# A change to a kernel

A Trainium2 kernel in raw Bass. Each change is traced through the code before it is run; then its result is given, and at the end why.

## The inputs

From the reference program:

~~~python
kernel_name = 'mk_seq_postln_d1_jaxref_r4_b829c3'
~~~

The reference program's inputs, by name, type and shape:

~~~text
L0_attn_x: float32 [8, 512, 256]
L0_attn_norm1_w: float32 [256]
L0_attn_norm1_b: float32 [256]
L0_attn_gate_w: float32 [256, 512]
L0_attn_gate_b: float32 [512]
L0_attn_state_w: float32 [256, 256]
L0_attn_state_b: float32 [256]
L0_attn_out_w: float32 [256, 256]
L0_attn_out_b: float32 [256]
L0_attn_norm2_w: float32 [256]
L0_attn_norm2_b: float32 [256]
L0_attn_mlp_w1: float32 [256, 1024]
L0_attn_mlp_b1: float32 [1024]
L0_attn_mlp_w2: float32 [1024, 256]
L0_attn_mlp_b2: float32 [256]
L0_ffn_ln_gamma: float32 [256]
L0_ffn_ln_beta: float32 [256]
L0_ffn_abel_w: float32 [256, 256]
L0_ffn_abel_b: float32 [256]
L0_ffn_moe_gate_w: float32 [256, 8]
L0_ffn_moe_gate_b: float32 [8]
L0_ffn_ew1: float32 [8, 256, 512]
L0_ffn_eb1: float32 [8, 512]
L0_ffn_ew2: float32 [8, 512, 256]
L0_ffn_eb2: float32 [8, 256]
L0_ffn_gens: float32 [3, 256, 256]
L0_ffn_gc_w: float32 [512, 1]
L0_ffn_gc_b: float32 [1]
~~~

## The kernel

This version passes the check below. Parts that the changes do not touch are left out, as marked.

~~~python
import concourse.bass as bass
from concourse import mybir
from contextlib import ExitStack
F32 = mybir.dt.float32
BF16 = mybir.dt.bfloat16
I32 = mybir.dt.int32
U32 = mybir.dt.uint32
ALU = mybir.AluOpType
ACT = mybir.ActivationFunctionType
AX = mybir.AxisListType
P = 128
BATCHES, TOKENS, D = 8, 512, 256
KC = D // P
TT = TOKENS // P
# ... lines 15 to 17 left out
NE, FE = 8, 512
FC = FE // P
# ... lines 20 to 64 left out
def phase_a(nc, t, kept, scratch, added):
# ... lines 66 to 71 left out
    with ctx:
# ... lines 73 to 141 left out
        st3, mv3 = sb("st3", [P, TT, 6]), sb("mv3", [P, TT, 2])
# ... lines 143 to 198 left out
        bank = [pb(f"bank{k}", [P, 512]) for k in range(8)]
        def token_pair(k):
            return bank[k][:, :].rearrange("p (t d) -> p t d", t=2)
# ... lines 202 to 207 left out
        st3_r, mv3_r, ve3_r, rs3_r, z4_r = [sem(n) for n in ("st3_r", "mv3_r", "ve3_r", "rs3_r", "z4_r")]
# ... lines 209 to 222 left out
        m_done, hf_r, h_head, h_tail, o_done, v_r = [sem(n) for n in (
            "m_done", "hf_r", "h_head", "h_tail", "o_done", "v_r")]
# ... lines 225 to 227 left out
        z4T_done, z4T_head, z4T_tail, ab_done, gelu_r, part_r, abx_r = [sem(n) for n in (
            "z4T_done", "z4T_head", "z4T_tail", "ab_done", "gelu_r", "part_r", "abx_r")]
        lg_r, picked_r, rank_done, pos_r, first_r, home_r, seen_r, route_r = [sem(n) for n in (
            "lg_r", "picked_r", "rank_done", "pos_r", "first_r", "home_r", "seen_r", "route_r")]
# ... lines 232 to 240 left out
        fill_r, zs_filled, tile_row_r = sem("fill_r"), sem("zs_filled"), sem("tile_row_r")
        raw_in = [sem(f"raw_in{k}") for k in range(RAW)]
        w1_head, w1_tail, fold_done, w2_head, w2_tail = [sem(n) for n in (
            "w1_head", "w1_tail", "fold_done", "w2_head", "w2_tail")]
        late_in, plus_one, turn_r, eb_done, eb_r, eb_out, eb_in = [sem(n) for n in (
            "late_in", "plus_one", "turn_r", "eb_done", "eb_r", "eb_out", "eb_in")]
        LAST = BATCHES - 1
        LAG = 2
        def fold_bank(m):
            return bank[(2, 0, 1, 4)[m] if m < 4 else (0, 1, 5, 4)[m % 4] if m < 4 * FC else (6, 7, 0, 1, 5, 4)[(m - 4 * FC) % 6]]
        def gate_bank(i, c):
            return bank[6 + c % 2 if i == 0 else c]
        def size_bank(i):
# ... lines 254 to 259 stand in the diff
        BUSY_BEFORE_TILES = 9
        def mat(k):
            return bank[k][:, :].rearrange("p (c d) -> p c d", c=KC)
        block = ctx.enter_context(nc.Block())
        @block.sync
        def _(sp):
            def load_x(i, par):
                wait(sp, z1_r, TT * (i - 1))
                sp.dma_start(x_in[:, par], t["x"][i].rearrange("(t p) d -> p t d", p=P)).then_inc(x_loaded, 16)
            def lay_biases(i, par):
                wait(sp, x1_r, 2 * i)
                sp.dma_start(x_ob[:, :, :], row4("out_b_row")).then_inc(ob_set, 16)
                wait(sp, v_r, 2 * (i - 1))
                sp.dma_start(x_res[:, par], row4("mlp_b2_row")).then_inc(b2_set, 16)
            def row4(name):
                return t[name].rearrange("p (a d) -> p a d", a=1).to_broadcast([P, TT, D])
# ... lines 276 to 310 left out
            def load_raw(n):
                if n >= RAW:
# ... lines 313 to 315 left out
                    else:
                        sp.wait_ge(fold_done, FC * (e + 1))
                elif n >= RAW - 2:
# ... lines 319 to 322 left out
            for i in range(BATCHES):
# ... lines 324 to 333 left out
                if i == 3:
                    sp.wait_ge(eb_out, 16)
                    sp.dma_start(ebias[:, :], eb_dram[:, :].rearrange("(a e) d -> a (e d)", a=1)
                                 .to_broadcast([P, NE * DG])).then_inc(eb_in, 16)
# ... lines 338 to 349 left out
            sp.wait_ge(v_r, 2 * BATCHES)
# ... lines 351 to 358 left out
        def _(pool):
# ... lines 360 to 370 left out
            def rstd(mv, ve_r, rs, rs_r, mv_r, b):
                pool.wait_ge(mv_r, TT * b + TT)
                nc.gpsimd.tensor_tensor(rs[:, :], mv[:, :, 1], eps_t[:, :], ALU.add).then_inc(ve_r, 1)
# ... lines 374 to 396 left out
                                    base=0, pattern=[[1, P]], channel_multiplier=-1).then_inc(const_r, 1)
            def rstd3(j):
                pool.wait_ge(ve3_r, 2 * j + 2)
                nc.gpsimd.tensor_tensor(rs3[:, :, :].rearrange("p a t -> p (a t)"),
                                        ve3[:, :, :].rearrange("p a t -> p (a t)"), neg_half[:, :], ALU.pow)\
                    .then_inc(rs3_r, 1)
            def add_x(i, par):
                src = t["x"][i].rearrange("(t p) d -> p t d", p=P)
                pool.wait_ge(ob_set, 16 * i + 16)
                nc.gpsimd.dma_start(x_ob[:, :, :], src, accum_op=ALU.add).then_inc(xob_r, 16)
                pool.wait_ge(b2_set, 16 * i + 16)
                nc.gpsimd.dma_start(x_res[:, par], src, accum_op=ALU.add).then_inc(xb2_r, 16)
            def add_x1(j, par):
# ... lines 410 to 416 stand in the diff
                nc.gpsimd.iota(rows[:, j % 2, :, HOME:HOME + 1].bitcast(I32), [[P, TT], [0, 1]], base=j * TOKENS,
                               channel_multiplier=1).then_inc(home_r, 1)
                pool.wait_ge(home_r, j + 1)
                pool.wait_ge(first_r, j + 1)
                pool.wait_ge(weight_r, 2 * j + 2)
                pool.wait_ge(z4_r, TT * j + TT)
                pool.wait_ge(pos_r, j + 1)
                for r in range(2):
                    for n in range(TT):
                        nc.gpsimd.indirect_dma_start(
# ... lines 427 to 434 stand in the diff
                if i > 0:
                    add_x1(i - 1, 1 - i % 2)
                add_x(i, i % 2)
                rstd(mv2, ve2_r, rs2, rs2_r, mv2_r, i)
                if i > 0:
                    rstd3(i - 1)
# ... lines 441 to 447 stand in the diff
        @block.scalar
        def _(act):
            def weight_heads(ns):
                for n in ns:
                    tile, _, k, width = weights[n]
                    act.wait_ge(w_in[n % 2], 16 * (n // 2) + 16)
                    nc.scalar.activation(tile[:, 0],
                                         staged[:, n % 2, 0:k * width].rearrange("p (k n) -> p k n", k=k),
                                         ACT.Copy).then_inc(w_head, 1)
            def turned_copy(n, s):
                act.wait_ge(turned, n + 1)
                nc.scalar.activation(aT[:, s], mat(s), ACT.Copy).then_inc(aT_r, 1)
            def norm1(i):
                for c in range(KC):
# ... lines 462 to 464 left out
                    nc.scalar.activation(xn[:, c], bank[6 + c if i == 0 else c][:, :], ACT.Identity,
# ... lines 466 to 473 left out
            def late_copies(ns):
                for n in ns:
# ... lines 476 to 510 left out
            def norm2(j):
                for c in range(KC):
                    act.wait_ge(z2T_done, 2 * j + c + 1)
                    wait(act, xn2_tail, j)
                    nc.scalar.activation(xn2[:, c], bank[5 + c][:, :], ACT.Identity, bias=n2b[:, c:c + 1],
# ... lines 516 to 527 left out
            def w2_heads(ms):
                for m in ms:
                    act.wait_ge(fold_done, m + 1)
                    nc.scalar.activation(w2_s[:, 0, m * DG:(m + 1) * DG], fold_bank(m)[:, 0:DG], ACT.Copy)\
                        .then_inc(w2_head, 1)
            def gap_exps(j):
                act.wait_ge(gap_r, j + 1)
                at = slice(j * TT, (j + 1) * TT)
                nc.scalar.activation(td[:, at], td[:, at], ACT.Exp).then_inc(gap_exp, 1)
            def decays(i):
                nc.scalar.preload_act_table_set("natural_log_exp_and_others")
# ... lines 539 to 542 left out
                if i >= LAG:
                    gap_exps(i - LAG)
# ... lines 545 to 547 left out
            def gelus(j, ks):
                for k in ks:
                    act.wait_ge(m_done, HC * j + k + 1)
                    wait(act, h_tail, HC * j + k + 1 - HR)
                    nc.scalar.activation(hf[:, k % HR], bank[5 + (2 + k) % 3][:, :], ACT.Gelu,
# ... lines 553 to 560 left out
            def z4_heads(j):
                wait(act, ab_done, TT * j)
                for c in range(KC):
                    act.wait_ge(z4T_done, KC * j + c + 1)
                    nc.scalar.activation(z4T_s[:, c], bank[turn_banks(j)[c]][:, :], ACT.Copy).then_inc(z4T_head, 1)
            def branch_gelus(j):
# ... lines 567 to 569 left out
                for n in range(TT):
                    act.wait_ge(ab_done, TT * j + n + 1)
                    nc.scalar.activation(abel[j % 2][:, n, 0:D], branch_bank(j, n)[:, 0:D], ACT.Gelu).then_inc(gelu_r, 1)
# ... lines 573 to 606 left out
                    norm1(i + 1)
                if i == 0:
                    late_copies((3,))
                    weight_heads((3,))
                    late_copies((4,))
                    weight_heads((4,))
                    late_copies(range(5, LATE))
            w1_heads(range(0, 5))
            w2_heads((0, 1))
            norm2(LAST)
            w2_heads((2, 3))
            gelus(LAST, range(0, 2))
            z4_heads(LAST - 1)
            gelus(LAST, range(2, HC))
# ... lines 621 to 636 stand in the diff
            act.wait_ge(xe_r, KC)
            nc.scalar.activation(xe_s[:, 0, 0:KC], xe[:, 0], ACT.Copy).then_inc(xe_head, 1)
        @block.vector
        def _(dve):
            links = [0]
            def mark(*ins):
                for i in ins:
                    i.then_inc(route_r, 1)
                links[0] += len(ins)
            def after_mark():
                dve.wait_ge(route_r, links[0])
            def link(*ins):
                mark(*ins)
                after_mark()
            def absolute_rows(m, n):
                nc.vector.tensor_reduce(rows_sum[:, n], m.rearrange("p g k n -> p (g k) n"), AX.X, ALU.add,
                                        apply_absolute_value=True).then_inc(norm_r, 1)
                dve.wait_ge(norm_r, 2 * n + 1)
                nc.vector.reduce_max(norm[:, n:n + 1], rows_sum[:, n], AX.X).then_inc(norm_r, 1)
            def weight_tails(ns):
                for n in ns:
                    tile, name, k, width = weights[n]
                    src = staged[:, n % 2, 0:k * width].rearrange("p (k n) -> p k n", k=k)
                    if name == "state_w":
                        dve.wait_ge(w_in[n % 2], 16 * (n // 2) + 16)
                        nc.vector.reduce_sum(mean_col[:, :], src, AX.X).then_inc(mean_done, 1)
                    dve.wait_ge(w_head, n + 1)
                    nc.vector.tensor_tensor(tile[:, 1], src, tile[:, 0], ALU.subtract).then_inc(w_tail, 1)
# ... lines 665 to 672 stand in the diff
            def normalise(dst, src, mv, rs, done):
                for n in range(TT):
                    nc.vector.tensor_scalar(dst[:, n], src[:, n], mv[:, n, 0:1], rs[:, n:n + 1],
                                            ALU.subtract, ALU.mult).then_inc(done, 1)
            def split(dst, src, head, tail, b):
                nc.vector.tensor_copy(dst[:, 0], src).then_inc(head, 1)
                dve.wait_ge(head, b + 1)
                nc.vector.tensor_tensor(dst[:, 1], src, dst[:, 0], ALU.subtract).then_inc(tail, 1)
            def norm1_stats(i, par):
                dve.wait_ge(x_loaded, 16 * i + 16)
                wait(dve, rs1_r, i)
                stats(x_in[:, par], st1, st1_r, mv1, mv1_r, i)
            def norm1_rows(i, par):
# ... lines 686 to 763 left out
            nc.vector.tensor_scalar(mean_full[:, :, :],
                                    mean_col[:, :].rearrange("p (k a) -> p k a", a=1).to_broadcast([P, KC, P]),
# ... lines 766 to 777 left out
            def late_updates(ns):
                for n in ns:
# ... lines 780 to 804 left out
            def turned_biases():
                dve.wait_ge(eb_done, 1)
                nc.vector.tensor_copy(eb2[:, :], bank[4][0:NE, 0:DG]).then_inc(eb_r, 1)
            def w1_tails(es):
                for e in es:
                    at = slice(e * (KC * FE), (e + 1) * (KC * FE))
                    dve.wait_ge(w1_head, e + 1)
                    nc.vector.tensor_tensor(w1_s[:, 1, at], raw[ring_place("ew1", e) % RAW], w1_s[:, 0, at], ALU.subtract)\
                        .then_inc(w1_tail, 1)
            def w2_tails(ms):
                for m in ms:
                    at = slice(m * DG, (m + 1) * DG)
                    dve.wait_ge(w2_head, m + 1)
                    nc.vector.tensor_tensor(w2_s[:, 1, at], fold_bank(m)[:, 0:DG], w2_s[:, 0, at], ALU.subtract)\
                        .then_inc(w2_tail, 1)
            def token_weights():
# ... lines 821 to 828 left out
                nc.vector.tensor_tensor(tok_b[:, :], tok_b[:, :], bank[4][0:1, 0:TW], ALU.add).then_inc(bias_r, 1)
# ... lines 830 to 865 left out
            def scans(i, j):
                for c in range(KC):
# ... lines 868 to 870 left out
                    nc.vector.scalar_tensor_tensor(u[:, c], bank[c][:, :], state_b[:, c:c + 1], delta[:, :],
                                                   ALU.add, ALU.mult).then_inc(u_r, 1)
                for c in range(KC):
# ... lines 874 to 876 left out
                    nc.vector.scalar_tensor_tensor(q[:, c], bank[2 + c][:, :], state_b[:, c:c + 1], u[:, c],
# ... lines 878 to 887 left out
                    late_updates((0,))
                for c in range(KC):
                    dve.wait_ge(y_head, 2 * i + c + 1)
                    nc.vector.tensor_tensor(y_s[:, 1, c], y[:, c], y_s[:, 0, c], ALU.subtract).then_inc(y_tail, 1)
                if j >= 0:
                    dots(j)
            def branch_sum(j, par, h):
                dve.wait_ge(xres_r, 16 * j + 16)
                dve.wait_ge(o_done, 2 * j + h + 1)
                wait(dve, z4_r, TT * j)
                wait(dve, abx_r, TT * j)
                nc.vector.tensor_tensor(v[:, 2 * h:2 * h + 2], token_pair(6 + h), x_res[:, par, 2 * h:2 * h + 2],
                                        ALU.add).then_inc(v_r, 1)
# ... lines 901 to 906 stand in the diff
                nc.vector.tensor_scalar(ve3[:, 1], mv3[:, :, 1], 1.0 + EPS, EPS * EPS, ALU.mult, ALU.add)\
                    .then_inc(ve3_r, 1)
            def norm3_rows(j):
                wait(dve, sent[j % 2], 16 * 2 * TT * (j // 2))
                wait(dve, z4T_done, KC * (j - 1))
                dve.wait_ge(rs3_r, j + 1)
                normalise(rows[:, j % 2, :, 0:D], v, mv3, rs3[:, 1], z4_r)
            def z4_tails(j):
                for c in range(KC):
# ... lines 916 to 924 stand in the diff
                    nc.vector.tensor_tensor(logits[:, n], logits[:, n], branch_bank(j, n)[:, TW:TW + NE], ALU.add)\
                        .then_inc(lg_r, 1)
            def tops(j):
                dve.wait_ge(lg_r, 2 * TT * j + 2 * TT)
                mark(*[nc.vector.max(top[:, n], logits[:, n]) for n in range(TT)])
            def top_indices(j):
                after_mark()
                mark(*[nc.vector.max_index(topi[:, n], top[:, n], logits[:, n]) for n in range(TT)])
            def top_floats(j):
                after_mark()
                wait(dve, sent[j % 2], 16 * 2 * TT * (j // 2))
                nc.vector.tensor_copy(rows[:, j % 2, :, FIRST:FIRST + 1].bitcast(I32),
                                      topi[:, :, 0:1]).then_inc(first_r, 1)
# ... lines 938 to 940 left out
            def one_hots(j):
                after_mark()
                mark(*[nc.vector.tensor_tensor(
                    oh[:, r, j % 2 * TT:j % 2 * TT + TT],
                    iota8[:, :].rearrange("p (a e) -> p a e", a=1).to_broadcast([P, TT, NE]),
                    topf[:, r].rearrange("p (n a) -> p n a", a=1).to_broadcast([P, TT, NE]), ALU.is_equal)
                    for r in range(2)])
            def picks(j):
                after_mark()
                wait(dve, rank_done, j)
                nc.vector.tensor_tensor(picked[:, :, :], oh[:, 0, j % 2 * TT:j % 2 * TT + TT], oh[:, 1, j % 2 * TT:j % 2 * TT + TT],
                                        ALU.add).then_inc(picked_r, 1)
            def count_on(j):
                dve.wait_ge(picked_r, j + 1)
                mark(nc.vector.reduce_sum(picked_sum[:, :], picked[:, :, :].rearrange("p n e -> p e n"), AX.X))
                after_mark()
                wait(dve, rank_done, j)
                nc.vector.tensor_tensor(seen[:, (j + 1) % 2], seen[:, j % 2], picked_sum[:, :], ALU.add)\
                    .then_inc(seen_r, 1)
            def places(j):
# ... lines 961 to 967 stand in the diff
                nc.vector.tensor_copy(pos[:, :, j * TT:(j + 1) * TT], posf[:, :, :]).then_inc(pos_r, 1)
            def dots(j, ns=range(TT)):
                wait(dve, part_r, TT * j)
                for n in ns:
                    dve.wait_ge(gelu_r, TT * j + n + 1)
                    nc.vector.scalar_tensor_tensor(scrap[:, n], abel[j % 2][:, n, 0:D], -1.0, gc1_row[:, :], ALU.mult,
                                                   ALU.mult, accum_out=abel[j % 2][:, n, D:DG]).then_inc(part_r, 1)
            def weigh(j):
                at = slice(j * TT, (j + 1) * TT)
                def tag(c):
                    return rows[:, j % 2, :, c]
                dve.wait_ge(gap_exp, j + 1)
                link(nc.vector.tensor_scalar(wv[:, :], td[:, at], 1.0, None, ALU.add))
# ... lines 981 to 985 left out
            def sums(j, ns=range(TT)):
                wait(dve, abx_stored, 16 * j)
                for n in ns:
                    nc.vector.scalar_tensor_tensor(abx[:, n], v[:, n], rs3[:, 0, n:n + 1], abel[j % 2][:, n, 0:D],
                                                   ALU.mult, ALU.add).then_inc(abx_r, 1)
            def routed(j, gj):
# ... lines 992 to 1003 left out
                if j >= 0:
                    logit_rows(j)
# ... lines 1006 to 1013 left out
            for i in range(BATCHES):
# ... lines 1015 to 1038 left out
                if i == LAST:
                    w1_tails((0,))
# ... lines 1041 to 1062 left out
                if i > 0:
                    branch_sum(i - 1, 1 - i % 2, 1)
                    norm3(i - 1)
# ... lines 1066 to 1072 left out
            w2_tails((0,))
            norm3_rows(LAST - 1)
            w1_tails((1, 2))
            gelu_tail(LAST, 0)
            gelu_tail(LAST, 1)
            w1_tails((3,))
            gelu_tail(LAST, 2)
            gelu_tail(LAST, 3)
            z4_tails(LAST - 1)
            w2_tails((1, 2, 3))
            gelu_tail(LAST, 4)
            gelu_tail(LAST, 5)
            w1_tails((4,))
            gelu_tail(LAST, 6)
            gelu_tail(LAST, 7)
            logit_rows(LAST - 1)
            picked_of(LAST - 1)
            dots(LAST - 1)
            sums(LAST - 1)
# ... lines 1092 to 1114 stand in the diff
                return x.rearrange("p (q a) -> p q a", a=1).to_broadcast([P, QT, NE])
            dve.wait_ge(cnt_done, 1)
            link(nc.vector.tensor_copy(cnt[:, :], bank[2][:, 0:NE]),
                 nc.vector.tensor_scalar(first_row[:, :], iota8[:, :], float(REGION), None, ALU.mult))
            link(nc.vector.tensor_tensor(
                over[:, :, :], cnt[:, :].rearrange("p (e a) -> p e a", a=1).to_broadcast([P, NE, 16]),
                iota16[:, :].rearrange("p (a m) -> p a m", a=1).to_broadcast([P, NE, 16]), ALU.is_gt),
                nc.vector.tensor_scalar(last_row[:, :], cnt[:, :], -float(SLOT), 0.0, ALU.add, ALU.max))
            link(nc.vector.reduce_sum(ntile[:, :], over[:, :, :], AX.X),
                 nc.vector.tensor_tensor(last_row[:, :], last_row[:, :], first_row[:, :], ALU.add))
# ... lines 1125 to 1136 stand in the diff
                 nc.vector.tensor_tensor(tprod[:, 1], below[:, :, :], each_tile(last_row[:, :]), ALU.mult))
            link(nc.vector.reduce_sum(rowf[:, :], tprod[:, 0], AX.X),
                 nc.vector.reduce_sum(limit[:, :], tprod[:, 1], AX.X))
            link(nc.vector.scalar_tensor_tensor(rowf[:, :], iotaq[:, :], float(SLOT), rowf[:, :], ALU.mult, ALU.add))
            nc.vector.tensor_tensor(tile_row[:, :], rowf[:, :], limit[:, :], ALU.min).then_inc(tile_row_r, 1)
            link(nc.vector.tensor_tensor(shift[:, :], rowf[:, :], limit[:, :], ALU.subtract))
            link(nc.vector.tensor_tensor(
# ... lines 1144 to 1150 stand in the diff
            dots(LAST, (2, 3))
            sums(LAST, (2, 3))
            w2_tails(range(6 * FC + 2, NE * FC))
            xe, xt, xe_s = kept["xe"], kept["xt"], kept["xe_s"]
            xb = kept["fetched"][:, :].rearrange("p (q b n) -> p q b n", q=4, b=SLOT // SQ)
            for n in range(FETCHED):
                dve.wait_ge(zs_in[n], 64)
                turn_rows(nc, xt[:, n], xb[:, n], xT_done)
            dve.wait_ge(xe_head, 1)
            nc.vector.tensor_tensor(xe_s[:, 0, KC:2 * KC], xe[:, 0], xe_s[:, 0, 0:KC], ALU.subtract).then_inc(xe_tail, 1)
        @block.tensor
        def _(pe):
            pe.wait_ge(ident_done, 3)
            def turn(src, banks, done):
                for c in range(KC):
                    for n in range(TT):
                        last = nc.tensor.transpose(bank[banks[c]][:, n * P:(n + 1) * P],
                                                   src[:, n, c * P:(c + 1) * P], ident[:, :])
# ... lines 1169 to 1193 left out
            def step_size(i):
                wait(pe, az_r, i)
                wait(pe, rz_r, i)
                wait(pe, pos_r, i - LAG)
# ... lines 1198 to 1205 left out
            def turn2(j):
                pe.wait_ge(z2_r, TT * j + TT)
                wait(pe, hf_r, HC * j)
                wait(pe, v_r, 2 * j - 1)
# ... lines 1210 to 1212 left out
            def turn4(j, i):
# ... lines 1214 to 1216 left out
                elif i == BATCHES:
                    pe.wait_ge(x1_r, 2 * LAST + 2)
                else:
                    pe.wait_ge(v_r, 2 * BATCHES)
                turn(rows[:, j % 2], turn_banks(j), z4T_done)
            def mlp_up(j, ms):
                def up_bank(m):
                    return bank[5 + (2 + m) % 3][:, :]
# ... lines 1225 to 1228 left out
                if 0 in ms:
                    pe.wait_ge(xn2_head, j + 1)
                    wait(pe, v_r, 2 * j)
# ... lines 1232 to 1243 left out
            def states(i):
                pe.wait_ge(g_tail, i + 1)
                pe.wait_ge(g_r, 4 * i + 4)
                wait(pe, gelu_r, TT * (i - LAG + 1))
                wait(pe, lg_r, 2 * TT * (i - LAG + 1))
                for c in range(KC):
                    split_product(nc, bank[c][:, :], lambda s, k: state_w[:, s, k, c * P:(c + 1) * P],
                                  lambda s, k: g_s[:, s, k], KC).then_inc(u_done, 1)
                pe.wait_ge(gg_tail, i + 1)
                for c in range(KC):
                    split_product(nc, bank[2 + c][:, :], lambda s, k: state_w[:, s, k, c * P:(c + 1) * P],
# ... lines 1255 to 1275 left out
            def token_bias():
# ... lines 1277 to 1279 left out
                for k in range(KC):
                    last = nc.tensor.matmul(bank[4][0:1, 0:TW], beta[:, k:k + 1], tok_f[:, k], start=k == 0,
                                            stop=k == KC - 1)
                last.then_inc(bias_done, 1)
            def branch(j, i):
                def of_tails(n):
                    for k in range(KC):
                        last = nc.tensor.matmul(branch_bank(j, n)[:, 0:TW + NE], z4T_s[:, KC + k, n * P:(n + 1) * P],
                                                tok_h[:, k], start=False, stop=k == KC - 1)
                    last.then_inc(ab_done, 1)
                pe.wait_ge(z4T_head, KC * (j + 1))
                if j == 0:
                    pe.wait_ge(tok_r, KC + 1)
                    pe.wait_ge(bias_r, 2)
                    pe.wait_ge(bias_set, 16)
                for n in range(TT):
                    at = slice(n * P, (n + 1) * P)
                    if n == KC:
                        pe.wait_ge(z4T_tail, KC * (j + 1))
                        for before in range(KC):
                            of_tails(before)
                    if i < BATCHES:
                        pe.wait_ge(g_r, 4 * i + n + 1)
                    elif n >= KC:
                        pe.wait_ge(x1_r, 2 * LAST + n - KC + 1)
                    if i > BATCHES:
                        pe.wait_ge(gelu_r, TT * j)
                        pe.wait_ge(lg_r, 2 * TT * j)
                    if i >= BATCHES:
                        pe.wait_ge(u_r, 2 * LAST + 2)
                    out = branch_bank(j, n)
                    nc.tensor.matmul(out[:, 0:TW + NE], ones[:, :], bias2[:, :], start=True, stop=False)
                    for k in range(KC):
                        nc.tensor.matmul(out[:, 0:TW], z4T_s[:, k, at], tok_h[:, k, 0:TW], start=False, stop=False)
                        nc.tensor.matmul(out[:, 0:TW], z4T_s[:, k, at], tok_l[:, k], start=False, stop=False)
                    if n >= KC:
                        of_tails(n)
            def ranks(j):
                pe.wait_ge(picked_r, j + 1)
                wait(pe, seen_r, j)
                pe.wait_ge(rz_r, min(j + LAG, LAST) + 1)
                wait(pe, pos_r, j)
# ... lines 1322 to 1329 stand in the diff
                                 start=False, stop=False)
                for n in range(TT - 1):
                    nc.tensor.matmul(out[:, n + 1:TT], ones[:, :], picked[:, n:n + 1, :].to_broadcast([P, TT - 1 - n, NE]),
                                     start=False, stop=False)
                nc.tensor.matmul(out, ones[:, :], seen[:, j % 2:j % 2 + 1, :].to_broadcast([P, TT, NE]),
                                 start=False, stop=True).then_inc(rank_done, 1)
            def turned_biases():
                pe.wait_ge(turn_r, KC)
                pe.wait_ge(az_r, 2)
                pe.wait_ge(rz_r, 2)
                for k in range(KC):
                    last = nc.tensor.matmul(bank[4][0:NE, 0:DG], eb2t[:, k], turnmat[:, k], start=k == 0,
                                            stop=k == KC - 1)
                last.then_inc(eb_done, 1)
            def fold(e, cs=range(FC)):
                at = ring_place("ew2t", e)
                pe.wait_ge(raw_in[at % RAW], 16 * (at // RAW) + 16)
                w2t = raw[at % RAW]
                for c in cs:
                    m = FC * e + c
                    if m == 0:
                        pe.wait_ge(x1_r, 2 * BATCHES)
                    elif m < 3:
                        pe.wait_ge(u_r, 2 * BATCHES)
                    elif m == 3:
                        pe.wait_ge(pos_r, LAST - 1)
                    elif m < 6:
                        pe.wait_ge(gelu_r, TT * (LAST - 1) + m - 3)
                        pe.wait_ge(lg_r, 2 * TT * LAST)
                    elif m == 6:
# ... lines 1360 to 1365 stand in the diff
                        pe.wait_ge(w2_tail, m - 5)
                    for k in range(KC):
                        last = nc.tensor.matmul(fold_bank(m)[:, 0:DG], w2t[:, k * FE + c * P:k * FE + (c + 1) * P],
                                                turnmat[:, k], start=k == 0, stop=k == KC - 1)
                    last.then_inc(fold_done, 1)
            def turn_mat(src, b, done):
                for m in range(KC):
                    for k in range(KC):
                        last = nc.tensor.transpose(mat(b)[:, k, m * P:(m + 1) * P], src[:, m, k * P:(k + 1) * P],
                                                   ident[:, :])
                last.then_inc(done, 1)
            def product(lhsT, rhs, b, done):
                for m in range(KC):
# ... lines 1379 to 1382 left out
            def busy(n):
                for _ in range(n):
                    nc.tensor.matmul(bank[3][:, 0:P], ident[:, :], ident[:, :], start=True, stop=True)
# ... lines 1386 to 1398 left out
            def late_turns(ns):
                for n in ns:
# ... lines 1401 to 1410 left out
            def late_steps(ns):
                for n in ns:
# ... lines 1413 to 1448 left out
            for i in range(BATCHES):
# ... lines 1450 to 1460 left out
                elif i == 1:
# ... lines 1462 to 1470 left out
                else:
# ... lines 1472 to 1474 left out
                    branch(j, i)
# ... lines 1476 to 1479 left out
                if j >= 0:
                    ranks(j)
# ... lines 1482 to 1493 left out
                    turned_biases()
                if i > 0:
                    mlp_down(i - 1, (1,))
            fold(0, (0, 1))
            turn2(LAST)
            fold(0, (2, 3))
            mlp_up(LAST, range(0, 2))
            pe.wait_ge(w2_tail, 1)
            turn4(LAST - 1, BATCHES)
            mlp_up(LAST, range(2, HC))
            pe.wait_ge(w2_tail, FC)
            branch(LAST - 1, BATCHES)
            mlp_down(LAST, (0,))
# ... lines 1507 to 1522 stand in the diff
            for n in range(BUSY_BEFORE_TILES):
                nc.tensor.matmul(bank[2 + n % 2][:, 0:DG], ident[:, :], turnmat[:, n % KC], start=True, stop=True)
    numbers = sorted(s.num for s in used)
    nc.gpsimd.sem_clear(range(numbers[0], numbers[-1] + 1))
    nc.all_engine_barrier()
def moe(nc, t, scratch, added, out):
    keep = ExitStack()
    with keep:
        def ksb(name, shape, dt=F32):
            return keep.enter_context(nc.sbuf_tensor(name, shape, dt))
        ident = ksb("ident_b", [P, P])
        gamma, beta = ksb("gamma", [P, KC]), ksb("beta", [P, KC])
        gamma_e, beta_e = ksb("gamma_e", [P, KC]), ksb("beta_e", [P, KC])
# ... lines 1536 to 1543 left out
        w2_s = words[:, W1:W1 + NE * FC * DG].bitcast(BF16).rearrange("p (s n) -> p s n", s=2)
        ebias = ksb("ebias", [P, NE * DG])
        eb1 = ksb("eb1", [P, NE * FC])
# ... lines 1547 to 1554 left out
        xe = tile_f[:, 2 * FC * SLOT:2 * (FC + KC) * SLOT].rearrange("p (b k n) -> p b k n", b=2, k=KC)
# ... lines 1556 to 1559 left out
def experts(nc, kept, scratch, out):
# ... lines 1561 to 1567 left out
    with ctx:
# ... lines 1569 to 1579 left out
        hf = tile_f[:, 0:2 * FC * SLOT].rearrange("p (b c n) -> p b c n", b=2, c=FC)
# ... lines 1581 to 1584 left out
        h_s = kept["shared"][:, 20 * D:28 * D].bitcast(BF16).rearrange("p (q s k n) -> p q s k n", q=2, s=2, k=FC)
# ... lines 1586 to 1654 left out
        def _(sp):
            def load(q, k):
# ... lines 1657 to 1662 left out
                elif q >= FETCHED:
# ... lines 1664 to 1703 left out
        def _(pool):
            def send(q, k):
                pool.wait_ge(ye_r, ST * q + ST)
                pool.wait_ge(placed, q - k % GROUP + GROUP)
                pool.sem_inc(ye_seen, 1)
                for s in range(ST):
                    nc.gpsimd.indirect_dma_start(
                        out=ys_dram[:, :],
                        out_offset=bass.IndirectOffsetOnAxis(ap=place[:, k, s:s + 1], axis=0),
                        in_=ye[:, k % 2, s, :], in_offset=None, bounds_check=2 * NTILES * P - 1, oob_is_err=False)\
                        .then_inc(ys_out[k % 4], 16)
# ... lines 1715 to 1723 left out
            over_tiles(pool, send)
# ... lines 1725 to 1729 left out
        def _(act):
# ... lines 1731 to 1737 left out
            def gelus(q, k):
                par = k % 2
                e = act.value_load(tile_expert[0:1, bass.ds(q, 1)], min_val=0, max_val=NE - 1)
                for c in range(FC):
# ... lines 1742 to 1744 left out
                    nc.scalar.activation(hf[:, par, c], up_bank[par][c // 2][:, c % 2], ACT.Gelu,
                                         bias=eb1[:, bass.ds(e * FC + c, 1)]).then_inc(hf_r, 1)
# ... lines 1747 to 1795 left out
        def _(dve):
            def places(q, k):
# ... lines 1798 to 1800 left out
                def each(v):
                    return v.rearrange("p (q a) -> p q a", a=1).to_broadcast([P, N, ST])
# ... lines 1803 to 1832 left out
            def split_hidden(q, k):
                par = k % 2
                wait(dve, down_done, ST * (q - 1))
                for c in range(0, FC, 2):
                    dve.wait_ge(hf_r, FC * q + c + 2)
                    nc.vector.tensor_copy(h_s[:, par, 0, c:c + 2], hf[:, par, c:c + 2]).then_inc(h_head, 1)
                for c in range(0, FC, 2):
                    dve.wait_ge(h_head, FC // 2 * q + c // 2 + 1)
# ... lines 1841 to 1846 left out
            def body(q, k):
# ... lines 1848 to 1861 left out
                elif k % GROUP == 0:
# ... lines 1863 to 1931 left out
        def _(pe):
            def up(q, r, e):
                par = r % 2
                pe.wait_ge(xe_tail, q + 1)
                for c in range(FC):
                    if c % 2 == 0:
                        wait(pe, hf_r, FC * (q - 2) + c + 2)
# ... lines 1939 to 1943 left out
            def down(q, r, e):
                par = r % 2
                pe.wait_ge(h_tail, 2 * q + 2)
                for n in range(ST):
                    wait(pe, yb_r, ST * (q - 1) + n + 1)
                    last = split_product(nc, down_bank[n][:, 0:DG],
                                         lambda s, k: h_s[:, par, s, k, n * P:(n + 1) * P],
                                         lambda s, k: w2_s[:, s, bass.ds(e * (FC * DG) + k * DG, DG)], FC)
# ... lines 1952 to 2024 left out
~~~

## The check

Each version is built for the chip and then run in the instruction-level simulator with its race detector on. The run must end, and the outputs must be finite and agree with the reference within bounds. A version can fail by a data race, a semaphore race, a deadlock, NaN or inf, wrong values, a read of memory that it has not written, or a refusal by the build. The simulator fills memory that was never written with NaN and refuses most reads of bytes that still belong to an earlier tile. The race detector takes semaphore waits and drains, with what follows from them, as order. Queue order serves between TensorE's matmuls and transposes, except in the row-tile case below; on another engine it does not order a compute instruction's write after an earlier compute instruction's read, whatever the distance. It also counts as data races, when nothing orders them, two engines on one PSUM bank and 32-partition quadrant, reads included; two matmuls from different row tiles of one tiling mode into one bank and quadrant; and two Pool instructions in which different Q7 cores both read or both write the same 16 partitions, the cores being counted from each operand's start partition. A wait on an engine's compute instruction covers its earlier compute instructions. Most reads of SBUF or PSUM bytes last written under another tensor's name are refused, padding included.

## Change 1, to the kernel above

~~~diff
--- before.py
+++ after.py
@@ -254,6 +254,8 @@
             return bank[7 if i == 0 else 4]
         def branch_bank(j, n):
             return bank[(2, 3, 6, 7)[n] if j == LAST else n]
+        def rank_bank(j):
+            return bank[5 if j == LAST else 4]
         def turn_banks(j):
             return (6, 7) if j == LAST else (2, 3)
         LATE = (SQ_MIN - 1) * GENS
@@ -410,7 +412,7 @@
                 pool.wait_ge(x1_r, 2 * j + 2)
                 pool.wait_ge(xb2_r, 16 * j + 16)
                 nc.gpsimd.dma_start(x_res[:, par], x1[:, :, :], accum_op=ALU.add).then_inc(xres_r, 16)
-            def send(j, rest=lambda: None):
+            def send(j, rest=lambda: None, after=TT):
                 if j == 0:
                     pool.wait_ge(zs_filled, 16 * NE)
                 wait(pool, sent[j % 2], 16 * 2 * TT * (j // 2))
@@ -427,8 +429,8 @@
                             out=zs_dram[:, :],
                             out_offset=bass.IndirectOffsetOnAxis(ap=pos[:, r, j * TT + n:j * TT + n + 1], axis=0),
                             in_=rows[:, j % 2, n, :], in_offset=None).then_inc(sent[j % 2], 16)
-                    if r == 0:
-                        rest()
+                        if r == 0 and n == after - 1:
+                            rest()
             for i in range(BATCHES):
                 if i < LAST:
                     rstd(mv1, ve1_r, rs1, rs1_r, mv1_r, i + 1)
@@ -441,7 +443,7 @@
                 if i >= LAG:
                     send(i - LAG)
             add_x1(LAST, LAST % 2)
-            send(LAST - 1, lambda: rstd3(LAST))
+            send(LAST - 1, lambda: rstd3(LAST), TT - 1)
             send(LAST)
             for s in sent:
                 pool.wait_ge(s, 16 * NTILES)
@@ -621,16 +623,16 @@
             branch_gelus(LAST - 1)
             gap_exps(LAST - 1)
             w1_heads(range(5, NE))
-            w2_heads(range(FC, 3 * FC))
+            w2_heads(range(FC, 2 * FC + 2))
             z4_heads(LAST)
-            w2_heads((3 * FC, 3 * FC + 1))
+            w2_heads((2 * FC + 2,))
+            nc.scalar.preload_act_table_set("natural_log_exp_and_others")
+            w2_heads((2 * FC + 3,))
+            gap_exps(LAST)
             nc.scalar.preload_act_table_set("gelu_and_others")
+            act.wait_ge(lg_r, 2 * TT * BATCHES)
             branch_gelus(LAST)
-            nc.scalar.preload_act_table_set("natural_log_exp_and_others")
-            w2_heads((3 * FC + 2,))
-            gap_exps(LAST)
-            w2_heads(range(3 * FC + 3, NE * FC))
-            nc.scalar.preload_act_table_set("gelu_and_others")
+            w2_heads(range(3 * FC, NE * FC))
             xe, xt, xe_s = kept["xe"], kept["xt"], kept["xe_s"]
             act.wait_ge(xT_done, 1)
             scale_rows(nc, xe[:, 0], xt[:, 0], kept["gamma_e"], kept["beta_e"], xe_r)
@@ -665,8 +667,12 @@
             def stt(dst, x, c, z):
                 return nc.vector.scalar_tensor_tensor(dst, x, c, z, ALU.mult, ALU.add)
             def stats(src, st, st_r, mv, mv_r, b):
-                for n in range(TT):
+                stats_of(src, st, st_r, range(TT))
+                spreads_of(st, st_r, mv, mv_r, b)
+            def stats_of(src, st, st_r, ns):
+                for n in ns:
                     nc.vector.bn_stats(st[:, n], src[:, n]).then_inc(st_r, 1)
+            def spreads_of(st, st_r, mv, mv_r, b):
                 dve.wait_ge(st_r, TT * b + TT)
                 for n in range(TT):
                     nc.vector.bn_aggr(mv[:, n], st[:, n]).then_inc(mv_r, 1)
@@ -901,6 +907,8 @@
             def norm3(j):
                 dve.wait_ge(v_r, 2 * j + 2)
                 stats(v, st3, st3_r, mv3, mv3_r, j)
+                norm3_spreads(j)
+            def norm3_spreads(j):
                 dve.wait_ge(mv3_r, TT * j + TT)
                 wait(dve, rs3_r, j)
                 nc.vector.tensor_scalar(ve3[:, 0], mv3[:, :, 1], 0.25, 0.25 * EPS, ALU.mult, ALU.add).then_inc(ve3_r, 1)
@@ -916,9 +924,9 @@
                     dve.wait_ge(z4T_head, KC * j + c + 1)
                     nc.vector.tensor_tensor(z4T_s[:, KC + c], bank[turn_banks(j)[c]][:, :], z4T_s[:, c], ALU.subtract)\
                         .then_inc(z4T_tail, 1)
-            def logit_rows(j):
+            def logit_rows(j, ready=gelu_r):
                 for n in range(TT):
-                    dve.wait_ge(gelu_r, TT * j + n + 1)
+                    dve.wait_ge(ready, TT * j + n + 1)
                     nc.vector.tensor_copy(logits[:, n], branch_bank(j, n)[:, D:TW]).then_inc(lg_r, 1)
                 dve.wait_ge(lg_r, 2 * TT * j + TT)
                 for n in range(TT):
@@ -961,7 +969,7 @@
                 dve.wait_ge(rank_done, j + 1)
                 link(nc.vector.tensor_tensor(
                     prod[:, :, :, :].rearrange("p r n e -> p r (n e)"),
-                    bank[3 if j == LAST else 4][:, 0:TT * NE].rearrange("p (a m) -> p a m", a=1).to_broadcast([P, 2, TT * NE]),
+                    rank_bank(j)[:, 0:TT * NE].rearrange("p (a m) -> p a m", a=1).to_broadcast([P, 2, TT * NE]),
                     oh[:, :, j % 2 * TT:j % 2 * TT + TT].rearrange("p r n e -> p r (n e)"), ALU.mult))
                 link(nc.vector.reduce_sum(posf[:, :, :].rearrange("p r n -> p (r n)"),
                                           prod[:, :, :, :].rearrange("p r n e -> p (r n) e"), AX.X))
@@ -1092,23 +1100,28 @@
             weigh(LAST - 1)
             places(LAST - 1)
             count_on(LAST - 1)
-            w1_tails((5, 6))
+            w1_tails((5,))
             branch_sum(LAST, LAST % 2, 0)
-            w1_tails((7,))
+            dve.wait_ge(v_r, 2 * LAST + 1)
+            stats_of(v, st3, st3_r, (0, 1))
             branch_sum(LAST, LAST % 2, 1)
-            norm3(LAST)
+            dve.wait_ge(v_r, 2 * LAST + 2)
+            stats_of(v, st3, st3_r, (2, 3))
+            spreads_of(st3, st3_r, mv3, mv3_r, LAST)
+            norm3_spreads(LAST)
             w2_tails(range(FC, 2 * FC))
             norm3_rows(LAST)
-            w2_tails(range(2 * FC, 3 * FC))
+            w1_tails((6,))
+            w2_tails((2 * FC, 2 * FC + 1))
             z4_tails(LAST)
-            w2_tails((3 * FC, 3 * FC + 1))
-            logit_rows(LAST)
+            w1_tails((7,))
+            w2_tails((2 * FC + 2,))
+            logit_rows(LAST, ab_done)
             picked_of(LAST)
-            w2_tails((3 * FC + 2,))
             count_on(LAST)
             weigh(LAST)
             places(LAST)
-            w2_tails((3 * FC + 3,))
+            w2_tails((2 * FC + 3,))
             def each_tile(x):
                 return x.rearrange("p (a e) -> p a e", a=1).to_broadcast([P, QT, NE])
             def each_query(x):
@@ -1125,12 +1138,12 @@
             link(nc.vector.tensor_tensor_scan(cumt[:, :], ones8[:, :], ntile[:, :], 0.0, ALU.mult, ALU.add))
             link(nc.vector.tensor_tensor(base[:, :], cumt[:, :], ntile[:, :], ALU.subtract),
                  nc.vector.tensor_tensor(below[:, :, :], each_tile(cumt[:, :]), each_query(iotaq[:, :]), ALU.is_le))
-            w2_tails(range(4 * FC, 5 * FC))
+            w2_tails(range(3 * FC, 4 * FC))
             link(nc.vector.reduce_sum(tef[:, :], below[:, :, :], AX.X),
                  nc.vector.scalar_tensor_tensor(first_row[:, :], base[:, :], -float(SLOT), first_row[:, :],
                                                 ALU.mult, ALU.add))
             link(nc.vector.tensor_scalar(tef[:, :], tef[:, :], float(NE - 1), None, ALU.min))
-            w2_tails((5 * FC, 5 * FC + 1))
+            w2_tails((4 * FC, 4 * FC + 1))
             link(nc.vector.tensor_copy(tile_expert[:, :], tef[:, :]),
                  nc.vector.tensor_tensor(below[:, :, :], each_tile(iota8[:, :]), each_query(tef[:, :]), ALU.is_equal))
             link(nc.vector.tensor_tensor(tprod[:, 0], below[:, :, :], each_tile(first_row[:, :]), ALU.mult),
@@ -1144,7 +1157,7 @@
                 again[:, :, :], iotap[:, :].rearrange("p (a s) -> p a s", a=1).to_broadcast([P, QT, ST]),
                 shift[:, :].rearrange("p (q a) -> p q a", a=1).to_broadcast([P, QT, ST]), ALU.is_lt))
             link(nc.vector.tensor_scalar(nowhere[:, :, :], again[:, :, :], float(NOWHERE), None, ALU.mult))
-            w2_tails(range(5 * FC + 2, 6 * FC))
+            w2_tails(range(4 * FC + 2, 6 * FC))
             dots(LAST, (0, 1))
             sums(LAST, (0, 1))
             w2_tails(range(6 * FC, 6 * FC + 2))
@@ -1322,8 +1335,8 @@
                 if j == 0:
                     pe.wait_ge(const_r, 4 + NE + 5)
                 if j == LAST:
-                    pe.wait_ge(gelu_r, TT * BATCHES)
-                out = bank[3 if j == LAST else 4][:, 0:TT * NE].rearrange("p (n e) -> p n e", e=NE)
+                    pe.wait_ge(w2_tail, 2 * FC + 3)
+                out = rank_bank(j)[:, 0:TT * NE].rearrange("p (n e) -> p n e", e=NE)
                 nc.tensor.matmul(out, tri[:, :], picked[:, :, :], start=True, stop=False)
                 nc.tensor.matmul(out, ones[:, :],
                                  ebase[:, :].rearrange("p (a e) -> p a e", a=1).to_broadcast([P, TT, NE]),
@@ -1360,6 +1373,8 @@
                         pe.wait_ge(hf_r, HC * BATCHES)
                     elif m == 7:
                         pe.wait_ge(pos_r, LAST)
+                    elif m in (16, 17):
+                        pe.wait_ge(gelu_r, TT * LAST + m - 13)
                     if m < 4 * FC:
                         wait(pe, w2_tail, m - 3)
                     elif m >= 4 * FC + 2:
@@ -1507,16 +1522,20 @@
             ranks(LAST - 1)
             mlp_down(LAST, (1,))
             fold(1)
-            fold(2)
+            fold(2, (0, 1))
             turn4(LAST, BATCHES + 1)
+            fold(2, (2,))
+            branch(LAST, BATCHES + 1)
+            fold(2, (3,))
             fold(3, (0, 1))
-            branch(LAST, BATCHES + 1)
+            ranks(LAST)
+            pe.wait_ge(pos_r, BATCHES)
             fold(3, (2,))
-            ranks(LAST)
-            fold(3, (3,))
             pe.wait_ge(seen_r, BATCHES)
+            pe.wait_ge(gelu_r, TT * LAST + 1)
             nc.tensor.matmul(bank[2][:, 0:NE], ones[:, :], seen[:, BATCHES % 2, :], start=True, stop=True)\
                 .then_inc(cnt_done, 1)
+            fold(3, (3,))
             for e in range(4, NE):
                 fold(e)
             pe.wait_ge(w2_tail, 6 * FC)
~~~

### Trace

**Step 1. Hunks in order.**
- `rank_bank(j)`: bank 5 for j=7, else 4; the last ranks used bank 3.
- Pool `send`: `rest()` moves into the n loop; `send(6)` runs `rstd3(7)` after three DMAs.
- ACT tail: heads 4..9, `z4_heads(7)`, head 10, exp table, head 11, `gap_exps(7)`, gelu table, wait `lg_r`, `branch_gelus(7)`, heads 12..31.
- `stats` split into `stats_of` and `spreads_of`; `norm3` split, with `norm3_spreads`.
- `logit_rows` takes `ready`; j=7 passes `ab_done`.
- `places` reads `rank_bank(j)`.
- DVE tail: `w1_tails` 6 and 7 later, halves of the statistics interleaved, w2 tails regrouped.
- PE: `ranks(7)` waits `w2_tail`; folds 16, 17 wait `gelu_r`; fold, branch and rank order changed; the count matmul waits `gelu_r`.

**Step 2. Pool send.** With `after=4`, `if r == 0 and n == after - 1` fires at n=3, r=0: the old place. With 3 it fires at n=2, once. `rstd3(7)` waits `ve3_r` 16, produced by `norm3_spreads(7)`. Does DVE need the rest of `send(6)` before that? `branch_sum(7)` waits `xres_r` 128, from `add_x1(LAST)`, ahead of the send. `norm3_rows(7)` waits `sent[1]`, not `sent[0]`, on which `send(6)` counts. No cycle through Pool.

**Step 3. Split statistics.** `branch_sum(7,...,0)` raises `v_r` to 15; `dve.wait_ge(v_r, 2 * LAST + 1)` is 15, and rows 0,1 of v are read. Half 1 writes rows 2,3 and raises `v_r` to 16, which is waited for. `st3_r` goes 28 to 30 to 32; `spreads_of` waits 4*7+4=32. `norm3_spreads` waits `mv3_r` 32. Old `mv3` and `v` readers are covered by `z4_r` 28 and `abx_r` 28 in `branch_sum`. Earlier batches still go through `stats` and `norm3`, which keep their order.

**Step 4. Coverage of tails.** W2 tails: 4..7; 8,9; 10; 11; 12..15; 16,17; 18..23; 24,25; 26..31. Each is once and ascending, so `w2_tail` = m+1 identifies m. Heads: 4..9, 10, 11, 12..31, also whole. W1 tails 5, 6, 7 each occur once, ascending.

**Step 5. PE folds against banks.** Fold m: 8→0, 9→1, 10→5, 11→4, 12→0, 13→1, 14→5, 15→4, 16→6, 17→7, 18→0. Waits `w2_tail` m-3: m=12 waits 9 (tail 8 read bank 0), m=13 waits 10, m=14 waits 11, m=15 waits 12. m=18 waits 13, which is tail 12 from bank 0. A tail waits for its head, so the ACT read is covered too.

**Step 6. Bank 5 for the last ranks.** Its prior content is fold 10. `pe.wait_ge(w2_tail, 2 * FC + 3)` is 11, exactly tail 10. DVE issues tail 10 before `logit_rows(7)`, so `picked_r` 8, which the ranks wait for first, comes after tail 10, and this wait adds no cycle. After the ranks, fold 14 reuses bank 5: `pe.wait_ge(pos_r, BATCHES)` is 8, signalled after the linked multiply that reads the bank. Ranks and reader both use `rank_bank`, so the bytes agree.

**Step 7. Does ACT collide with DVE on banks 2, 3, 6, 7?** Formerly DVE waited for each gelu. Now DVE reads after `ab_done` 28+n+1; ACT waits `lg_r` 2*4*8=64. Each j gives four copies and four adds, so 64 arrives after the last add. The two engines' reads are separated in the new direction. PE's next branch tile is in another bank; after the branch it writes 4, 0, 1, 5, none of them read here.

**Step 8. Reuse of the branch banks.** The count matmul writes bank 2 after `gelu_r` 29, the gelu of n=0; that gelu itself follows `lg_r` 64, so both readers are done. Fold 16: 28+16-13=31, the gelu of n=2, bank 6. Fold 17: 32, n=3, bank 7. Bank 3 is written by the warm-up matmuls only after `w2_tail` 24; ACT issued all gelus before head 12, and head completion covers earlier ACT instructions. The count copy from bank 2 precedes those tails on DVE.

**Step 9. Turn and branch inputs.** `turn4(7)` writes banks 6,7 after `v_r` 16, when both `branch_sum` reads are done. ACT's `z4_heads(7)` waits `ab_done` 28 before rewriting `z4T_s`. Branch tiles n=0,1 write banks 2,3 after `gelu_r` 28 and `lg_r` 56. Tiles n=2,3 write 6,7 after `z4T_tail` 16.

**Step 10. Walk for a cycle.**
- DVE tails 4..7 need heads 4..7, needing fold(1); fold 7 needs `pos_r` 7, issued earlier by `places(6)`.
- DVE `norm3_rows(7)` yields `z4_r` 32. PE reaches `turn4(7)` after folds 8,9 (`w2_tail` 5, 6).
- ACT heads 8,9, then `z4_heads(7)`; DVE w1 tail 6, tails 8,9, `z4_tails(7)`.
- PE fold 10 (waits 7), branch(7), fold 11 (8), folds 12,13 (9, 10).
- DVE w1 tail 7, tail 10, logits, `picked_of(7)`. ACT head 11 needs only fold 11, then `gap_exps(7)`.
- PE ranks; DVE `count_on`, `weigh` (`gap_exp` 8), `places`, tail 11.
- PE fold 14, count matmul on `seen_r` 8 and `gelu_r` 29. DVE waits `cnt_done`; ACT's gelus need `lg_r`, already met.
- PE fold 15 waits 12, given by tail 11, which DVE issues before its `cnt_done` wait. Folds 16,17 need gelus. Folds 18..23 need 13..18, all from DVE tails 12..17 in turn.

No cycle among printed waits.

**Step 11. The raw ring.** Loads of `ew2t` wait for a slot's earlier user, and w1 tails 6 and 7 moved later. Tail 6 comes after `norm3_rows(7)`, which needs no fold beyond 7, so fold(2) may depend on it. Tail 7 follows `z4_tails(7)`, so fold(3) may depend on it, but fold(2) may not. `ring_place` and RAW are left out; the printed lines show no such dependence, and the matter stays open.

**Step 12. Other state.** `logits` is rewritten without the gelu wait: its earlier readers, max and max_index, are covered by `after_mark()` in `top_floats`. `abel` is still read behind `gelu_r` in `dots`, and `sums` follows on the same rows. Its rewrite guard in `branch_gelus`, lines 567 to 569, is left out and not altered.

Table sets: the Trainium skill's "ScalarE: Activation LUTs" says that one set is active at a time and copy is filler in every set. Exp runs under the exp set, gelus after the gelu preload, heads under either. This closes wrong values from tables.

**Step 13. Weighing.** The riskiest new access is DVE reading the branch banks before ACT does; `act.wait_ge(lg_r, 2 * TT * BATCHES)` closes it against the PSUM collision rule, and `pe.wait_ge(w2_tail, 2 * FC + 3)` closes bank 5. The residual risk is a hang through the unseen weight ring, then an unseen guard that relied on the old gelu wait. The forecast is a pass.

Verdict before the run: it passes the check (chance of passing: 85 in 100).

### Result

The version passed the check. It also gave the right result on a Trainium2 chip.

## Why change 1 passed

A near version failed with a data race:

~~~text
PsumBankConflict: PSUM bank conflict (core 0): Activation READ(bank2) and the earlier DVE READ(bank2) both use PSUM bank 2, partitions 0-31, and nothing orders them: the earlier instruction is DVE instruction #920 and engine Activation is only synchronized with DVE instructions through #917.
Prior Instruction I-3567 : DVE TensorCopy wait:S[ab_done]>=29 out=[dt.float32@logits_set:[[32, 128], [1, 8]]] in=[dt.float32@bank2_set+256:[[512, 128], [1, 8]]]  update:S[lg_r]++1
[cut]
~~~

From that version to this one (the hunks that bear on the fault; 5 others are left out):

~~~diff
--- before.py
+++ after.py
@@ -625,11 +627,11 @@
             z4_heads(LAST)
             w2_heads((2 * FC + 2,))
+            nc.scalar.preload_act_table_set("natural_log_exp_and_others")
+            w2_heads((2 * FC + 3,))
+            gap_exps(LAST)
             nc.scalar.preload_act_table_set("gelu_and_others")
+            act.wait_ge(lg_r, 2 * TT * BATCHES)
             branch_gelus(LAST)
-            nc.scalar.preload_act_table_set("natural_log_exp_and_others")
-            w2_heads((2 * FC + 3, 3 * FC))
-            gap_exps(LAST)
-            w2_heads(range(3 * FC + 1, NE * FC))
-            nc.scalar.preload_act_table_set("gelu_and_others")
+            w2_heads(range(3 * FC, NE * FC))
             xe, xt, xe_s = kept["xe"], kept["xt"], kept["xe_s"]
             act.wait_ge(xT_done, 1)
~~~

The easiest place to break is the pair of readers of the last branch banks. `logit_rows(LAST, ab_done)` no longer waits for the gelu, so DVE `tensor_copy` and the ACT gelu of the same bank both become ready at the same `ab_done` value (29 for n=0, bank 2). They read different columns, but that does not help: the message counts two reads in one bank and quadrant, and the PSUM page says the same, with error 1004 and mostly wrong reads on the chip.

`act.wait_ge(lg_r, 2 * TT * BATCHES)` keeps it right. Each batch gives four copies and four adds, so 64 is reached only after DVE's last read. In the passing kernel before the change, the order ran the other way: `dve.wait_ge(gelu_r, TT * j + n + 1)`.

The near version had `branch_gelus(LAST)` directly after the gelu preload, without that `lg_r` wait. The repair also moves `gap_exps(LAST)`, with its wait on `gap_r`, ahead of the gelus; the line that raises `gap_r` is not printed, and neither difference was run alone. Its message names this pair: Activation READ(bank2) against DVE #920, which waits `ab_done>=29` and increments `lg_r`, with ACT synchronized only through #917.

The later gelus also needed their banks held. The count matmul waits `gelu_r` 29, folds 16 and 17 wait 31 and 32, and the last ranks use bank 5 behind `w2_tail` 11. What removing those alone would do: not run.

The trace in hindsight. The forecast was right. Step 7 decided it: it recounts `lg_r` to 64 and orders ACT's reads after DVE's last add. Steps 6 and 8 close the bank reuse behind it. Step 11 rested on left-out lines (`ring_place`, RAW, the load waits) and step 12 on the unprinted lines of `branch_gelus`. The pass settles that no hang through the weight ring and no race on `abel` appears in the simulator. The chip run gave the right result.

To carry over. When a reader of a PSUM bank stops waiting for the other engine's read of that bank, check that the other engine now waits for it, since two reads on one bank and quadrant collide. Then check that each later writer of the bank waits for whichever read became last.
